# A change to a kernel

A Trainium2 kernel in raw Bass for eight cores. Each change is traced through the code before it is run; then its result is given, and at the end why.

## The inputs

From the reference program:

~~~python
kernel_name = 'mk_cond_seq_d4_seqx_r4_31fcd0'
~~~

The reference program's inputs, by name, type and shape, before any split over the cores:

~~~text
x: float32 [16, 256, 256]
cond_2048: float32 [16, 512]
mask_BxSx1_fk1: float32 [16, 256, 1]
mask_BxS_ff1: float32 [16, 256]
mask_BxS_ik0: int32 [16, 256]
L0_cond_ln_w: float32 [256]
L0_cond_ln_b: float32 [256]
L0_cond_Wq: float32 [256, 256]
L0_cond_bq: float32 [256]
L0_cond_Wk: float32 [256, 256]
L0_cond_bk: float32 [256]
L0_cond_Wv: float32 [256, 256]
L0_cond_bv: float32 [256]
L0_cond_W_emb: float32 [512, 512]
L0_cond_b_emb: float32 [512]
L0_cond_ln2_w: float32 [256]
L0_cond_ln2_b: float32 [256]
L0_cond_W_out: float32 [256, 256]
L0_cond_b_out: float32 [256]
L1_cond_norm_w: float32 [256]
L1_cond_norm_b: float32 [256]
L1_cond_q_w: float32 [256, 256]
L1_cond_q_b: float32 [256]
L1_cond_k_w: float32 [256, 256]
L1_cond_k_b: float32 [256]
L1_cond_v_w: float32 [256, 256]
L1_cond_v_b: float32 [256]
L1_cond_emb_w: float32 [512, 512]
L1_cond_emb_b: float32 [512]
L1_cond_sb_norm_w: float32 [256]
L1_cond_sb_norm_b: float32 [256]
L1_cond_out_w: float32 [256, 256]
L1_cond_out_b: float32 [256]
L2_cond_norm_scale: float32 [256]
L2_cond_norm_bias: float32 [256]
L2_cond_Wq: float32 [256, 256]
L2_cond_bq: float32 [256]
L2_cond_Wk: float32 [256, 256]
L2_cond_bk: float32 [256]
L2_cond_Wv: float32 [256, 256]
L2_cond_bv: float32 [256]
L2_cond_film_emb_W: float32 [512, 512]
L2_cond_film_emb_b: float32 [512]
L2_cond_film_norm_scale: float32 [256]
L2_cond_film_norm_bias: float32 [256]
L2_cond_film_out_W: float32 [256, 256]
L2_cond_film_out_b: float32 [256]
L3_cond_ln_g: float32 [256]
L3_cond_ln_b: float32 [256]
L3_cond_ada_w: float32 [768, 512]
L3_cond_ada_b: float32 [768]
L3_cond_in_proj_w: float32 [1024, 256]
L3_cond_conv_w: float32 [512, 4]
L3_cond_conv_b: float32 [512]
L3_cond_x_proj_w: float32 [96, 512]
L3_cond_dt_proj_w: float32 [512, 64]
L3_cond_dt_proj_b: float32 [512]
L3_cond_A_log: float32 [512, 16]
L3_cond_D_param: float32 [512]
L3_cond_out_proj_w: float32 [256, 512]
~~~

## The kernel

This version passes the check below. Parts that the changes do not touch are left out, as marked.

~~~python
from contextlib import ExitStack
import numpy as np
import concourse.bass as bass
from concourse import mybir
F32 = mybir.dt.float32
BF16 = mybir.dt.bfloat16
I32 = mybir.dt.int32
ALU = mybir.AluOpType
ACT = mybir.ActivationFunctionType
AX = mybir.AxisListType
P = 128
CORES = 8
B, T, D = 2, 256, 256
E = 512
TT = T // P
FT = D // P
KE = E // P
BT = B * T
EPS = 1e-5
LANES = range(B)
LINEAR_STEP = {0: 0, 2: 1}
HEADS = (8, 16, 16)
DI, N, RANK, TAPS = 2 * D, 16, 64, 4
MT = DI // P
# ... lines 25 to 27 left out
BLOCKS = BT // P
SH = HEADS[1]
DH = D // SH
HG = 4
GROUPS_OF_HEADS = SH // HG
HEAD_ROWS = P // HG
MAX_ROW, MASK_ROW = DH, DH + 1
PADDED = GROUPS_OF_HEADS * P
VW = 32
# ... lines 37 to 42 left out
ROWS = {0: ("bq", "bv", "b_out"), 1: ("bv", "b_out"), 2: ("bq", "bv", "b_out")}
class Signal:
    def __init__(self, sem, per=1):
        self.sem, self.per = sem, per
    def nth(self, step, n):
        return step * self.per + n
def wait(eng, signal, step, n=1):
    eng.wait_ge(signal.sem, signal.nth(step, n))
def k_tiles(dram):
    return dram.rearrange("(k p) n -> p k n", p=P)
def columns_of(vectors):
    at, views = 0, {}
# ... lines 55 to 58 left out
def stay_warm(pe, spare, ident, n):
    for _ in range(n):
        pe.matmul(spare[:, 0:P], ident[:], ident[:], start=True, stop=True)
class Persistent:
    def __init__(self, nc, ctx):
        def sb(name, shape, dt=F32):
            return ctx.enter_context(nc.sbuf_tensor(name, shape, dt))
        self.x = sb("x_rows", [P, B * TT, D])
        self.ident = sb("ident", [P, P])
        self.vectors = sb("vectors", [P, VECTOR_COLUMNS])
        self.col = columns_of(self.vectors)
# ... lines 70 to 74 left out
        self.gate = sb("gate", [P, B, D])
# ... lines 76 to 81 left out
        self.eps = sb("eps", [P, TT])
# ... lines 83 to 85 left out
def attention_layers(nc, a, keep):
    used = []
    with ExitStack() as ctx:
        def sb(name, shape, dt=F32):
            return ctx.enter_context(nc.sbuf_tensor(name, shape, dt))
# ... lines 91 to 97 left out
        x, ident, col = keep.x, keep.ident, keep.col
        w = [sb("w0", [P, FT, 4, D]), None, sb("w2", [P, FT, 4, D])]
        Q, K, V, OUT = range(4)
        w_pad, w_vo = sb("w1_padded", [P, FT, 2, PADDED]), sb("w1_vo", [P, FT, 2, D])
        row_store = [sb(f"row_vectors{l}", [P, len(ROWS[l]), D]) for l in range(3)]
        row = [{n: row_store[l][:, i, :] for i, n in enumerate(ROWS[l])} for l in range(3)]
# ... lines 104 to 115 left out
        gate_b = sb("gate_b", [P, D])
        emb_w = [sb(f"emb_w{l}", [P, KE, (3 if l == 3 else 2) * D]) for l in range(4)]
# ... lines 118 to 120 left out
        rows = lanes("rows", [P, TT, D])
        feats = lanes("feats", [P, FT, T])
# ... lines 123 to 127 left out
        q_rows = lanes("q_rows", [P, TT, D])
        q_max = lanes("q_max", [P, TT * max(HEADS)])
        q_rsum = lanes("q_rsum", [P, TT * max(HEADS)])
        q_feats = lanes("q_feats", [P, FT, T])
        v_rows = lanes("v_rows", [P, TT, D])
        v_bias = lanes("v_bias", [P, TT, D])
        att = lanes("att", [P, FT, P])
        y = lanes("y", [P, TT, D])
        mask_pad = lanes("mask_pad", [P, T])
        k_pad = lanes("k_pad", [P, GROUPS_OF_HEADS, T])
# ... lines 138 to 147 stand in the diff
        bank_b = [ctx.enter_context(nc.psum_tensor(f"bank_b_{p}", [P, 1024], F32)) for p in LANES]
# ... lines 149 to 161 stand in the diff
            return bank[:, 0:TT * D].rearrange("p (t f) -> p t f", t=TT)
        def by_group(bank):
# ... lines 164 to 169 stand in the diff
            return x[:, p * TT:(p + 1) * TT, :]
        x_in = [sem(f"x_in{p}") for p in LANES]
        vec_in, cond_in, mask_in = sem("vec_in"), sem("cond_in"), [sem(f"mask_in{l}") for l in range(3)]
# ... lines 173 to 175 left out
        gate_b_in = sem("gate_b_in")
        made, ident_made, filled, keep_made = sem("made"), sem("ident_made"), sem("filled"), sem("keep_made")
        eps_added = [sem(f"eps_added_{p}") for p in LANES]
        cond_ready, emb_rowed, emb_copied, emb_done, mod_step = (
            sem(n) for n in ("cond_ready", "emb_rowed", "emb_copied", "emb_done", "mod_step"))
        pad_made = signals("pad_made")
        gate_done, gate_ready, rate_step = (sem(n) for n in ("gate_done", "gate_ready", "rate_step"))
        N_FILLS = 3 * B
        x_stats, x_rstd, x_normed = signals("x_stats"), signals("x_rstd"), signals("x_normed")
        x_turned, feats_ready = signals("x_turned"), signals("feats_ready")
        v_done, v_read, v_ready = signals("v_done"), signals("v_read"), signals("v_ready")
        y_ready, y_stats, y_rstd, y_normed = signals("y_ready"), signals("y_stats"), signals("y_rstd"), signals("y_normed")
        h_turned, h_ready, out_done = signals("h_turned"), signals("h_ready"), signals("out_done")
        bias_kept = signals("bias_kept")
        bias_added, x_ready = signals("bias_added"), signals("x_ready")
        k_done, k_biased, k_masked, k_exp = signals("k_done"), signals("k_biased"), signals("k_masked"), signals("k_exp")
# ... lines 192 to 194 left out
        q_done, q_read, q_maxed = signals("q_done"), signals("q_read"), signals("q_maxed")
        q_shifted, q_exp = signals("q_shifted"), signals("q_exp")
        q_summed, q_inverted = signals("q_summed"), signals("q_inverted")
        q_turned, q_ready = signals("q_turned"), signals("q_ready")
        att_done, att_ready, y_done = signals("att_done"), signals("att_ready"), signals("y_done")
        key_done, key_ready, query_done, query_ready = (
            signals(n) for n in ("key_done", "key_ready", "query_done", "query_ready"))
        raw_done, max_ready = signals("raw_done"), signals("max_ready")
# ... lines 203 to 217 stand in the diff
            for m in range(FT):
                for k in range(FT):
                    last = pe.matmul(by_feat(bank)[:, m, :], weight[:, k, m * P:(m + 1) * P], source[:, k, :],
                                     start=(k == 0), stop=(k == FT - 1))
            last.then_inc(done.sem, 1)
        MOD_STEPS = 5
        def embed_rows(pe, l):
            pe.wait_ge(cond_ready, 1)
            pe.wait_ge(emb_in[l], 16)
            for k in range(KE):
                last = pe.matmul(emb_bank[l][k * HEAD_ROWS:(k + 1) * HEAD_ROWS, :], cond_wide[:, k, :],
                                 emb_w[l][:, k, 0:2 * D], start=True, stop=True)
            if l == 3:
                for k in range(KE):
                    last = pe.matmul(gate_bank[k * HEAD_ROWS:(k + 1) * HEAD_ROWS, 0:D], cond_wide[:, k, :],
                                     emb_w[l][:, k, 2 * D:3 * D], start=True, stop=True)
            last.then_inc(emb_rowed, 1)
        def embed_columns(pe, l):
            pe.wait_ge(emb_copied, l + 1)
            for m in range(2 * FT):
                last = pe.matmul(emb_ps[l][:, m, :], emb_rows[l][:, m * P:(m + 1) * P], pick[:], start=True, stop=True)
            last.then_inc(emb_done, 1)
        def embed_gate(pe):
            for b in LANES:
                last = pe.matmul(gate_ps[:, b, :], pick_wide[:, b, :], emb_rows[3][:, 2 * D:3 * D], start=True, stop=True)
            last.then_inc(gate_done, 1)
# ... lines 244 to 274 stand in the diff
                wait(pe, k_normed[p] if v_first else k_exp[p], 0 if v_first else i)
                for t in range(TT):
                    for f in range(FT):
                        last = pe.transpose(by_row(bank_b[p])[:, t, f * P:(f + 1) * P],
# ... lines 279 to 285 stand in the diff
                wait(pe, k_ready[p], i)
                for f in range(FT):
                    for t in range(TT):
                        last = pe.matmul(bank_a[p][:, f * P:(f + 1) * P], att_w[p][:, t, f * P:(f + 1) * P],
# ... lines 290 to 296 stand in the diff
                for t in range(TT):
                    for f in range(FT):
                        last = pe.matmul(by_row(bank_b[p])[:, t, f * P:(f + 1) * P], q_feats[p][:, f, t * P:(t + 1) * P],
                                         att[p][:, f, :], start=True, stop=True)
# ... lines 301 to 399 stand in the diff
                for f in range(FT):
                    last = act.activation(feats[p][:, f, :], by_feat(bank_a[p])[:, f, :], ACT.Identity,
                                          bias=col[f"ln_b{l}"][:, f:f + 1], scale=col[f"ln_w{l}"][:, f:f + 1])
                last.then_inc(feats_ready[p].sem, 1)
        def scalar_end(act, l):
            act.wait_ge(mod_step, MOD_STEPS * (l + 1))
# ... lines 406 to 412 stand in the diff
            i = LINEAR_STEP[l]
            for p in LANES:
                wait(act, k_masked[p], i)
                for f in range(FT):
                    last = act.activation(k_feats[p][:, f, :], k_feats[p][:, f, :], ACT.Exp, bias=k_negmax[p][:, f:f + 1],
# ... lines 418 to 422 left out
            act.activation(q_rows[0][:], q_rows[0][:], ACT.Exp).then_inc(q_exp[0].sem, 1)
            for p in LANES:
                wait(act, k_turned[p], i)
                act.activation(k_rows[p][:], by_row(bank_b[p]), ACT.Copy).then_inc(k_ready[p].sem, 1)
            wait(act, q_shifted[1], i)
            act.activation(q_rows[1][:], q_rows[1][:], ACT.Exp).then_inc(q_exp[1].sem, 1)
            for p in LANES:
                wait(act, q_turned[p], i)
                act.activation(q_feats[p][:], by_feat(upper(bank_b[p])), ACT.Copy).then_inc(q_ready[p].sem, 1)
        def copy_rows(act, l):
            act.wait_ge(emb_rowed, l + 1)
            last = act.activation(emb_rows[l][:, 0:2 * D], emb_bank[l], ACT.Copy)
            if l == 3:
                last = act.activation(emb_rows[l][:, 2 * D:3 * D], gate_bank[:, 0:D], ACT.Copy)
            last.then_inc(emb_copied, 1)
        def scalar_softmax(act):
# ... lines 439 to 465 stand in the diff
            dve.tensor_scalar(gain[l][:], emb[l][:, scale, :], 1.0, None, ALU.add).then_inc(mod_step, 1)
            dve.wait_ge(mod_step, n + 2)
            dve.tensor_tensor(keep.mod_scale[l][:], gain[l][:], col[f"mod_w{l}"].unsqueeze(2).broadcast_to([P, FT, B]),
                              ALU.mult).then_inc(mod_step, 1)
            dve.tensor_tensor(gain[l][:], gain[l][:], col[f"mod_b{l}"].unsqueeze(2).broadcast_to([P, FT, B]), ALU.mult)\
               .then_inc(mod_step, 1)
            dve.wait_ge(mod_step, n + 4)
            dve.tensor_tensor(keep.mod_shift[l][:], gain[l][:], emb[l][:, shift, :], ALU.add).then_inc(mod_step, 1)
        def row_stats(dve, p, source, done):
            for t in range(TT):
                dve.bn_stats(stats[p][:, t, :], source[:, t, :])
            dve.drain()
            for t in range(TT):
                last = dve.bn_aggr(mean_var[p][:, t, :], stats[p][:, t, :])
            last.then_inc(done.sem, 1)
        def row_norm(dve, p, l, source, rstd_done, done):
            wait(dve, rstd_done, l)
            for t in range(TT):
                last = dve.tensor_scalar(rows[p][:, t, :], source[:, t, :], mean_var[p][:, t, 0:1], rstd[p][:, t:t + 1],
                                         ALU.subtract, ALU.mult)
# ... lines 486 to 491 stand in the diff
                                   keep_row[l][:, p * TT:(p + 1) * TT].unsqueeze(2).broadcast_to([P, TT, D]), ALU.mult)\
                    .then_inc(bias_kept[p].sem, 1)
        def gpsimd_rstd(pool, l, after):
            for p in LANES:
                if after == "x":
                    row_rstd(pool, p, l, x_stats[p], x_rstd[p], 2 * l + 1)
                else:
                    row_rstd(pool, p, l, y_stats[p], y_rstd[p], 2 * l + 2)
        def row_rstd(pool, p, l, stats_done, done, nth):
            wait(pool, stats_done, l)
# ... lines 502 to 519 stand in the diff
                    row_norm(dve, p, l, y[p], y_rstd[p], y_normed[p])
            else:
                for p in LANES:
                    wait(dve, y_ready[p], l)
                    row_stats(dve, p, y[p], y_stats[p])
                for p in LANES:
# ... lines 526 to 542 stand in the diff
                    dve.tensor_scalar(mask_bias[p][:], key_mask[l][:, p, :], 1.0, 1e6, ALU.subtract, ALU.mult)\
                       .then_inc(mask_made[p].sem, 1)
                else:
                    dve.tensor_scalar(mask_bias[p][:], key_mask[l][:, p, :], 1.0, -1e30, ALU.is_equal, ALU.mult)\
                       .then_inc(mask_made[p].sem, 1)
            for p in LANES:
# ... lines 549 to 553 left out
                last.then_inc(k_biased[p].sem, 1)
                wait(dve, k_biased[p], i)
                dve.tensor_reduce(k_negmax[p][:], k_feats[p][:], AX.X, ALU.max, negate=True).then_inc(k_masked[p].sem, 1)
            for p in LANES:
                wait(dve, q_done[p], i)
                dve.tensor_tensor(q_rows[p][:], by_row(bank_a[p]), row[l]["bq"].unsqueeze(1).broadcast_to([P, TT, D]),
                                  ALU.add).then_inc(q_read[p].sem, 1)
# ... lines 561 to 575 left out
            for p in LANES:
                wait(dve, v_done[p], l)
# ... lines 578 to 583 left out
            for p in LANES:
                wait(dve, att_done[p], i)
                wait(dve, k_inverted[p], i)
                got = bank_a[p][:, 0:FT * P].rearrange("p (f e) -> p f e", e=P)
# ... lines 588 to 607 left out
        def pad_key_mask(dve):
            dve.wait_ge(mask_in[1], 16 * B)
            for p in LANES:
                dve.tensor_scalar(mask_pad[p][:], mask_pad[p][:], 1.0, 1e6, ALU.subtract, ALU.mult).then_inc(pad_made[p].sem, 1)
        def vector_softmax(dve):
            l = 1
            def keys(p):
# ... lines 615 to 662 stand in the diff
                              .broadcast_to([P, TT * SH, DH]), ALU.mult).then_inc(y_ready[p].sem, 1)
        with nc.Block() as block:
            @block.sync
            def _(sp):
                for p in LANES:
                    sp.dma_start(x_lane(p), a["x"][p].rearrange("(t p) d -> p t d", p=P)).then_inc(x_in[p], 16)
                for first in (Q, V):
# ... lines 670 to 672 left out
                sp.dma_start(emb_w[0][:], k_tiles(a["emb_w"][0])).then_inc(emb_in[0], 16)
                sp.dma_start(w_pad[:], a["w1_padded"].rearrange("(k p) m n -> p k m n", p=P)).then_inc(w_in[1], 16)
                sp.dma_start(w_vo[:], a["w1_vo"].rearrange("(k p) m n -> p k m n", p=P)).then_inc(w_in[1], 16)
                sp.dma_start(row_store[1][:], a["rows"][1].partition_broadcast(P)).then_inc(w_in[1], 16)
                for p in LANES:
                    sp.dma_start(mask_pad[p][:], a["mask"][1][p]).then_inc(mask_in[1], 16)
                for l in (1, 2, 3):
                    sp.dma_start(emb_w[l][:], k_tiles(a["emb_w"][l])).then_inc(emb_in[l], 16)
                sp.dma_start(gate_b[:], a["gate_b"].partition_broadcast(P)).then_inc(gate_b_in, 16)
# ... lines 682 to 686 left out
                sp.dma_start(row_store[2][:], a["rows"][2].partition_broadcast(P)).then_inc(w_in[2], 16)
# ... lines 688 to 690 left out
            def _(pool):
# ... lines 692 to 701 left out
                for j in range(KE):
                    pool.memset(cond_wide[:, j, B:HEAD_ROWS], 0.0).then_inc(filled, 1)
# ... lines 704 to 720 left out
                wait(pool, bias_kept[B - 1], 0)
# ... lines 722 to 735 left out
                pool.wait_ge(ident_made, 1)
                make(pool.tensor_tensor(keep.skip[:], ident[:].unsqueeze(1).broadcast_to([P, MT, P]),
                                        col["d"].unsqueeze(2).broadcast_to([P, MT, P]), ALU.mult))
# ... lines 739 to 746 stand in the diff
                pe.wait_ge(ident_made, 1)
                stay_warm(pe, upper(bank_b[0]), ident, 12)
                tensor_begin(pe, 0)
                pe.wait_ge(w0_in[0], 16)
# ... lines 751 to 763 stand in the diff
                tensor_end(pe, 2)
            @block.scalar
            def _(act):
                act.dma_start(keep.vectors[:], a["vectors"]).then_inc(vec_in, 16)
                act.dma_start(row_store[0][:], a["rows"][0].partition_broadcast(P)).then_inc(w_in[0], 16)
# ... lines 769 to 771 left out
                act.wait_ge(cond_in, 16)
                act.wait_ge(filled, KE)
                act.activation(cond_wide[:, :, 0:B], cond[:], ACT.Silu).then_inc(cond_ready, 1)
# ... lines 775 to 791 stand in the diff
                dve.tensor_scalar(keep.decay_rate[:], keep.decay_rate[:], -1.0, None, ALU.mult).then_inc(rate_step, 1)
# ... lines 793 to 799 stand in the diff
                dve.tensor_scalar(keep2[:], keep2_raw[:], 1.0, None, ALU.not_equal).then_inc(keep_made, 1)
# ... lines 801 to 807 stand in the diff
                for p in LANES:
                    wait(dve, x_ready[p], 2)
    nc.all_engine_barrier()
# ... lines 811 to 814 left out
PAIRS = N // 2
LAG = 2
TAIL = 4
def mamba(nc, a, keep, out):
# ... lines 819 to 822 left out
    with ExitStack() as ctx:
        def sb(name, shape, dt=F32):
            return ctx.enter_context(nc.sbuf_tensor(name, shape, dt))
        def ps(name, shape):
            return ctx.enter_context(nc.psum_tensor(name, shape, F32))
        def sem(name):
            return ctx.enter_context(nc.semaphore(name))
        col, ident, x = keep.col, keep.ident, keep.x
# ... lines 831 to 833 left out
        rows = [sb(f"m_rows_{p}", [P, TT, D]) for p in LANES]
        feats = sb("m_feats", [P, FT, BT])
# ... lines 836 to 855 left out
        def bank(i):
# ... lines 857 to 864 left out
        x_stats, x_rstd, x_normed = sem("m_x_stats"), sem("m_x_rstd"), sem("m_x_normed")
        eps_added, gated = sem("m_eps_added"), sem("gated")
        x_turned, feats_ready = sem("m_x_turned"), sem("m_feats_ready")
# ... lines 868 to 881 left out
        out_done, out_ready = sem("m_out_done"), sem("m_out_ready")
# ... lines 883 to 912 left out
        def see_part(eng, b, q):
            j, at = q - (MT - 1) * PAIRS, lane_columns(b)
            return eng.tensor_tensor(seen[q % NS][:, :, at], state[q % NH][:, :, at], c_rep[:, 2 * j:2 * j + 2, at], ALU.mult)
        with nc.Block() as block:
            @block.sync
            def _(sp):
# ... lines 919 to 928 left out
                sp.wait_ge(keep.stored, 16 * B)
            @block.gpsimd
            def _(pool):
                for b in LANES:
                    pool.wait_ge(x_stats, b + 1)
                    pool.tensor_tensor(rstd[b][:], mean_var[b][:, :, 1], keep.eps[:], ALU.add).then_inc(eps_added, 1)
                    pool.wait_ge(eps_added, b + 1)
                    pool.tensor_tensor(rstd[b][:], rstd[b][:], keep.minus_half[:], ALU.pow).then_inc(x_rstd, 1)
# ... lines 937 to 940 left out
                for b in LANES:
                    pool.tensor_tensor(keep.gated_out_w[:, b], keep.out_w[:],
                                       keep.gate[:, b, :].unsqueeze(1).broadcast_to([P, MT, D]), ALU.mult).then_inc(gated, 1)
# ... lines 944 to 966 left out
            def _(pe):
                def project_in(out_tile, e, done):
# ... lines 969 to 971 left out
                    last.then_inc(done, 1)
# ... lines 973 to 991 left out
                def make_inflow(m, i):
# ... lines 993 to 1000 left out
                    for k in range(BLOCKS):
                        for r in range(P // rows_each):
                            at = slice(r * rows_each, (r + 1) * rows_each)
                            tile = (fours if count == 4 else twos)[:, r * BT:(r + 1) * BT]
                            target = tile.rearrange("p (t k j) -> p t k j", k=BLOCKS, j=count)[:, :, k, :]
# ... lines 1006 to 1028 left out
                def turn_y_last(b):
                    m, target = MT - 1, lane_bank[b]
# ... lines 1031 to 1189 left out
            def _(dve):
# ... lines 1191 to 1236 left out
                def scan_part(b, n):
                    s, i, at = (MT - 1) * N + n, group_of(n), lane_columns(b)
# ... lines 1239 to 1286 left out
        keep = Persistent(nc, ctx)
        attention_layers(nc, a, keep)
        mamba(nc, a, keep, out)
def kernel(**inputs):
# ... lines 1291 to 1319 left out
    def padded_mask(m):
        rows = np.ones((len(m), HG, HEAD_ROWS, T), m.dtype)
# ... lines 1322 to 1326 left out
    vector.update(bk0=columns(layer[0]["bk"]), bk2=columns(layer[2]["bk"]), bq1=columns(pad_bias["bq"].reshape(-1)),
                  bk1=columns(pad_bias["bk"].reshape(-1)))
    vector.update(emb_b3=columns(ssm["ada_b"][0:2 * D]), mod_w3=columns(ssm["ln_g"]), mod_b3=columns(ssm["ln_b"]),
                  conv=ssm["conv_w"].reshape(MT, P, TAPS).transpose(1, 0, 2).reshape(P, MT * TAPS),
                  conv_b=columns(ssm["conv_b"]), dt_b=columns(ssm["dt_proj_b"]), d=columns(ssm["D_param"]),
                  a_log=ssm["A_log"].reshape(MT, P, N).transpose(1, 0, 2).reshape(P, MT * N))
# ... lines 1333 to 1339 left out
        "rows": [tensor(f"rows{l}", [np.stack([layer[l][n] for n in ROWS[l]])]) for l in range(3)],
# ... lines 1341 to 1344 left out
        "emb_w": [tensor(f"emb_w{l}", [layer[l]["emb_w"] if l < 3 else ssm["ada_w"].T]) for l in range(4)],
        "gate_b": tensor("gate_b", [ssm["ada_b"][2 * D:3 * D]]),
# ... lines 1347 to 1357 left out
~~~

## The check

Each version is built for the chip and then run in the instruction-level simulator with its race detector on. The run must end, and the outputs must be finite and agree with the reference within bounds. A version can fail by a data race, a semaphore race, a deadlock, NaN or inf, wrong values, a read of memory that it has not written, or a refusal by the build. The simulator fills memory that was never written with NaN and refuses most reads of bytes that still belong to an earlier tile.

## Change 1, to the kernel above

~~~diff
--- before.py
+++ after.py
@@ -138,10 +138,11 @@
         q_pad = lanes("q_pad", [P, GROUPS_OF_HEADS, T])
         negmax = lanes("negmax", [P, TT, GROUPS_OF_HEADS, P])
         flat = [t[:].rearrange(pattern) for t, pattern in
-                ((emb_w[0], "p k n -> p (k n)"), (w[0], "p k m n -> p (k m n)"), (emb_w[1], "p k n -> p (k n)"),
-                 (emb_w[2], "p k n -> p (k n)"))]
+                ((emb_w[0], "p k n -> p (k n)"), (w[0], "p k m n -> p (k m n)"), (emb_w[1], "p k n -> p (k n)"))]
+        warm = sb("warm", [P, TT])
         v_heads = lanes("v_heads", [P, TT, SH, VW])
-        probs = [flat[2 + j].rearrange("p (h s t) -> p h s t", h=HG, s=TT) for j in range(2)]
+        probs = [t[:, at:at + HG * T].rearrange("p (h s t) -> p h s t", h=HG // 2, s=TT)
+                 for t, at in ((flat[0], HG * T), (flat[1], HG * T), (flat[2], 0), (flat[2], HG * T))]
         y_heads = [flat[p][:, 0:HG * T].rearrange("p (g t) -> p g t", t=T) for p in LANES]
         y_rsum = lanes("y_rsum", [P, TT * SH])
         bank_a = [ctx.enter_context(nc.psum_tensor(f"bank_a_{p}", [P, 1024], F32)) for p in LANES]
@@ -149,13 +150,17 @@
         banks = [bank_a, bank_b]
         def upper(bank):
             return bank[:, 512:1024]
-        emb_bank = [upper(bank) for bank in (bank_b[1], bank_a[0], bank_b[0], bank_b[1])]
-        emb_ps = [upper(bank_b[1])[:, i * 2 * FT * B:(i + 1) * 2 * FT * B].rearrange("p (m b) -> p m b", b=B)
-                  for i in (0, 0, 1, 2)]
+        emb_bank = [upper(bank) for bank in (bank_b[1], bank_a[0], bank_b[1], bank_a[0])]
+        emb_ps = [upper(bank)[:, 0:2 * FT * B].rearrange("p (m b) -> p m b", b=B)
+                  for bank in (bank_b[1], bank_b[1], bank_a[0], bank_b[1])]
         gate_bank = upper(bank_a[1])
-        gate_ps = gate_bank.rearrange("p (b d) -> p b d", b=B)
-        score_bank = [(bank_a[p], bank_b[p]) for p in LANES]
-        head_bank = [bank_b[1], bank_a[1]]
+        gate_ps = upper(bank_b[0]).rearrange("p (b d) -> p b d", b=B)
+        key_slot, query_slot = [bank_a[p] for p in LANES], [bank_b[p] for p in LANES]
+        value_slot = [bank_a[1], upper(bank_a[1])]
+        raw_ring = [(bank_a[0], bank_b[0]), (bank_a[1], bank_b[1], bank_a[0])]
+        score_ring = (bank_b[0], bank_a[0], bank_a[1])
+        max_slot = [bank_b[0], bank_b[1]]
+        head_slot, turn_slot = bank_b[1], [bank_a[0], bank_b[1]]
         def by_feat(bank):
             return bank[:, 0:FT * T].rearrange("p (f t) -> p f t", f=FT)
         def by_row(bank):
@@ -164,6 +169,10 @@
             return bank[:].rearrange("p (g t) -> p g t", g=GROUPS_OF_HEADS)
         def by_pair(bank):
             return bank[:].rearrange("p (h s t) -> p h s t", h=HG // 2, s=TT)
+        h_turn = [[by_feat(bank_a[1]), by_feat(upper(bank_a[1]))] if l == 1 else [by_feat(bank_a[p]) for p in LANES]
+                  for l in range(3)]
+        h_out = [[by_row(bank_b[0]), by_row(upper(bank_b[0]))] if l == 1 else [by_row(bank_b[p]) for p in LANES]
+                 for l in range(3)]
         def by_head(rows_tile, heads):
             return rows_tile.rearrange("p t (h e) -> p (t h) e", h=heads)
         def x_lane(p):
@@ -203,15 +212,15 @@
         max_turned, query_shifted = signals("max_turned"), signals("query_shifted")
         scores_done, exp_ready, pv_done = signals("scores_done"), signals("exp_ready"), signals("pv_done")
         yh_ready, yh_turned, y_inverted = signals("yh_ready"), signals("yh_turned"), signals("y_inverted")
-        def turn_rows(pe, bank, source, done):
+        def turn_rows(pe, target, source, done):
             for f in range(FT):
                 for t in range(TT):
-                    last = pe.transpose(by_feat(bank)[:, f, t * P:(t + 1) * P], source[:, t, f * P:(f + 1) * P], ident[:])
+                    last = pe.transpose(target[:, f, t * P:(t + 1) * P], source[:, t, f * P:(f + 1) * P], ident[:])
             last.then_inc(done.sem, 1)
-        def project_rows(pe, bank, source, weight, done):
+        def project_rows(pe, target, source, weight, done):
             for t in range(TT):
                 for k in range(FT):
-                    last = pe.matmul(by_row(bank)[:, t, :], source[:, k, t * P:(t + 1) * P], weight[:, k, :],
+                    last = pe.matmul(target[:, t, :], source[:, k, t * P:(t + 1) * P], weight[:, k, :],
                                      start=(k == 0), stop=(k == FT - 1))
             last.then_inc(done.sem, 1)
         def project_feats(pe, bank, source, weight, done):
@@ -244,31 +253,33 @@
         def tensor_begin(pe, l):
             for p in LANES:
                 wait(pe, x_normed[p], l)
-                turn_rows(pe, bank_a[p], rows[p], x_turned[p])
+                turn_rows(pe, by_feat(bank_a[p]), rows[p], x_turned[p])
+        def turn_normed_y(pe, l, p):
+            wait(pe, y_normed[p], l)
+            turn_rows(pe, h_turn[l][p], rows[p], h_turned[p])
+        def project_h(pe, l, p):
+            wait(pe, h_ready[p], l)
+            project_rows(pe, h_out[l][p], feats[p], w_vo[:, :, 1, :] if l == 1 else w[l][:, :, OUT, :], out_done[p])
         def tensor_end(pe, l):
             for p in LANES:
-                if l == 1 and p == 1:
-                    stay_warm(pe, upper(bank_b[0]), ident, 14)
-                wait(pe, y_normed[p], l)
-                turn_rows(pe, bank_a[p], rows[p], h_turned[p])
-            if l < 2:
+                turn_normed_y(pe, l, p)
+            if l == 0:
                 stay_warm(pe, upper(bank_a[1]), ident, 4)
             for p in LANES:
-                wait(pe, h_ready[p], l)
-                project_rows(pe, bank_b[p], feats[p], w_vo[:, :, 1, :] if l == 1 else w[l][:, :, OUT, :], out_done[p])
+                project_h(pe, l, p)
         def tensor_linear(pe, l):
             i, v_first = LINEAR_STEP[l], l == 2
             for p in LANES:
                 wait(pe, feats_ready[p], l)
                 project_feats(pe, bank_b[p], feats[p], w[l][:, :, K, :], k_done[p])
             for p in LANES:
-                project_rows(pe, bank_a[p], feats[p], w[l][:, :, Q, :], q_done[p])
+                project_rows(pe, by_row(bank_a[p]), feats[p], w[l][:, :, Q, :], q_done[p])
             if l == 0:
                 pe.wait_ge(w0_in[1], 16)
             else:
-                pe.wait_ge(gate_ready, 1)
-            for p in LANES:
-                project_rows(pe, upper(bank_a[p]), feats[p], w[l][:, :, V, :], v_done[p])
+                pe.wait_ge(mod_step, 3 * MOD_STEPS)
+            for p in LANES:
+                project_rows(pe, by_row(upper(bank_a[p])), feats[p], w[l][:, :, V, :], v_done[p])
             if l == 0:
                 embed_rows(pe, 0)
             for p in LANES:
@@ -279,7 +290,7 @@
                                             k_feats[p][:, f, t * P:(t + 1) * P], ident[:])
                 last.then_inc(k_turned[p].sem, 1)
             wait(pe, q_exp[0], i)
-            turn_rows(pe, upper(bank_b[0]), q_rows[0], q_turned[0])
+            turn_rows(pe, by_feat(upper(bank_b[0])), q_rows[0], q_turned[0])
             att_w, att_x = (v_rows, k_rows) if v_first else (k_rows, v_rows)
             for p in LANES:
                 wait(pe, v_ready[p], l)
@@ -290,7 +301,7 @@
                                          att_x[p][:, t, f * P:(f + 1) * P], start=(t == 0), stop=(t == TT - 1))
                 last.then_inc(att_done[p].sem, 1)
             wait(pe, q_exp[1], i)
-            turn_rows(pe, upper(bank_b[1]), q_rows[1], q_turned[1])
+            turn_rows(pe, by_feat(upper(bank_b[1])), q_rows[1], q_turned[1])
             for p in LANES:
                 wait(pe, att_ready[p], i)
                 wait(pe, q_ready[p], i)
@@ -301,99 +312,117 @@
                 last.then_inc(y_done[p].sem, 1)
             if l == 0:
                 embed_columns(pe, 0)
-        def project_padded(pe, p, n, done):
-            bank = score_bank[p][n]
-            for g in range(GROUPS_OF_HEADS):
+            else:
+                embed_rows(pe, 3)
+                embed_columns(pe, 3)
+                embed_gate(pe)
+        PAIRS_OF_HEADS = SH // 2
+        def project_padded(pe, p, target, n, done, halves):
+            for g in range(2 * halves[0], 2 * halves[-1] + 2):
                 for k in range(FT):
-                    last = pe.matmul(by_group(bank)[:, g, :], w_pad[:, k, 1 - n, g * P:(g + 1) * P], feats[p][:, k, :],
+                    last = pe.matmul(by_group(target[p])[:, g, :], w_pad[:, k, 1 - n, g * P:(g + 1) * P], feats[p][:, k, :],
                                      start=(k == 0), stop=(k == FT - 1))
                 if g % 2 == 1:
                     last.then_inc(done[p].sem, 1)
         def head_rows(tile, j, g):
             return tile[j * HEAD_ROWS:(j + 1) * HEAD_ROWS, g, :]
-        def scores(pe, banks_of, left, right, g, done):
+        def scores(pe, slots, left, right, g, done):
             for half in range(TT):
                 for j in range(HG):
-                    last = pe.matmul(by_pair(banks_of[j // 2])[:, j % 2, half, :],
+                    last = pe.matmul(by_pair(slots[j // 2])[:, j % 2, half, :],
                                      head_rows(left, j, g)[:, half * P:(half + 1) * P], head_rows(right, j, g),
                                      start=True, stop=True)
             last.then_inc(done.sem, 1)
-        def raw_scores(pe, p, g, s):
-            scores(pe, score_bank[s], q_pad[p], k_pad[p], g, raw_done[p])
+        def raw_slot(p, u):
+            return raw_ring[p][u % len(raw_ring[p])]
+        def raw_scores(pe, p, g):
+            free = 2 * g + 2 - len(raw_ring[p])
+            if free > 0:
+                wait(pe, max_ready[p], 0, free)
+            scores(pe, [raw_slot(p, 2 * g + i) for i in range(2)], q_pad[p], k_pad[p], g, raw_done[p])
+        def score_unit(p, u):
+            return p * PAIRS_OF_HEADS + u
+        def key_scores(pe, p, g):
+            n = score_unit(p, 2 * g)
+            free = n + 2 - len(score_ring)
+            if free > PAIRS_OF_HEADS:
+                wait(pe, exp_ready[1], 0, free - PAIRS_OF_HEADS)
+            elif free > 0:
+                wait(pe, exp_ready[0], 0, free)
+            scores(pe, [score_ring[(n + i) % len(score_ring)] for i in range(2)], k_pad[p], q_pad[p], g, scores_done[p])
         def turn_max(pe, p):
-            wait(pe, max_ready[p], 0, 2 * GROUPS_OF_HEADS)
+            wait(pe, max_ready[p], 0, PAIRS_OF_HEADS)
             for g in range(GROUPS_OF_HEADS):
                 for half in range(TT):
-                    last = pe.transpose(by_group(bank_a[1])[:, g, half * P:(half + 1) * P], negmax[p][:, half, g, :], ident[:])
+                    last = pe.transpose(by_group(max_slot[p])[:, g, half * P:(half + 1) * P], negmax[p][:, half, g, :], ident[:])
             last.then_inc(max_turned[p].sem, 1)
         def weigh_values(pe, p, g):
+            wait(pe, exp_ready[p], 0, 2 * g + 2)
             for half in range(TT):
                 for j in range(HG):
-                    last = pe.matmul(head_bank[p][j * VW:(j + 1) * VW, g * T:(g + 1) * T], v_heads[p][:, half, g * HG + j, :],
-                                     probs[g % 2][:, j, half, :], start=(half == 0), stop=(half == TT - 1))
+                    last = pe.matmul(by_group(head_slot)[j * VW:(j + 1) * VW, g, :], v_heads[p][:, half, g * HG + j, :],
+                                     probs[score_unit(p, 2 * g + j // 2) % len(probs)][:, j % 2, half, :],
+                                     start=(half == 0), stop=(half == TT - 1))
             last.then_inc(pv_done[p].sem, 1)
-        def key_scores(pe, p, g):
-            if g == 0:
-                wait(pe, query_shifted[p], 0)
-            scores(pe, score_bank[0], k_pad[p], q_pad[p], g, scores_done[p])
         def turn_heads(pe, p):
             wait(pe, yh_ready[p], 0)
             for t in range(TT):
                 for g in range(SH // HG):
-                    last = pe.transpose(head_bank[p][:, (t * 4 + g) * P:(t * 4 + g + 1) * P],
+                    last = pe.transpose(turn_slot[p][:, (t * 4 + g) * P:(t * 4 + g + 1) * P],
                                         y_heads[p][:, g, t * P:(t + 1) * P], ident[:])
             last.then_inc(yh_turned[p].sem, 1)
         def tensor_softmax(pe):
             l = 1
             wait(pe, feats_ready[0], l)
-            project_padded(pe, 0, 0, key_done)
-            project_padded(pe, 0, 1, query_done)
-            for later in (1, 2, 3):
-                embed_columns(pe, later)
-            embed_gate(pe)
+            project_padded(pe, 0, key_slot, 0, key_done, (0, 1))
+            project_padded(pe, 0, query_slot, 1, query_done, (0, 1))
             wait(pe, feats_ready[1], l)
-            pe.wait_ge(gate_ready, 1)
-            project_padded(pe, 1, 0, key_done)
+            project_padded(pe, 1, key_slot, 0, key_done, (0,))
             wait(pe, key_ready[0], 0, GROUPS_OF_HEADS)
             wait(pe, query_ready[0], 0, GROUPS_OF_HEADS)
-            raw_scores(pe, 0, 0, 0)
-            pe.wait_ge(mod_step, 4 * MOD_STEPS)
-            project_padded(pe, 1, 1, query_done)
-            wait(pe, max_ready[0], 0, 2)
-            raw_scores(pe, 0, 1, 0)
+            raw_scores(pe, 0, 0)
+            project_padded(pe, 1, key_slot, 0, key_done, (1,))
+            pe.wait_ge(mod_step, 2 * MOD_STEPS)
+            project_padded(pe, 1, query_slot, 1, query_done, (0,))
+            raw_scores(pe, 0, 1)
+            project_padded(pe, 1, query_slot, 1, query_done, (1,))
+            raw_scores(pe, 0, 2)
             wait(pe, key_ready[1], 0, GROUPS_OF_HEADS)
-            project_rows(pe, bank_a[1], feats[0], w_vo[:, :, 0, :], v_done[0])
-            wait(pe, max_ready[0], 0, 4)
-            raw_scores(pe, 0, 2, 0)
-            project_rows(pe, upper(bank_a[1]), feats[1], w_vo[:, :, 0, :], v_done[1])
-            wait(pe, max_ready[0], 0, 6)
-            raw_scores(pe, 0, 3, 0)
+            for p in LANES:
+                project_rows(pe, by_row(value_slot[p]), feats[p], w_vo[:, :, 0, :], v_done[p])
+                if p == 0:
+                    raw_scores(pe, 0, 3)
             wait(pe, query_ready[1], 0, GROUPS_OF_HEADS)
             for p in LANES:
                 wait(pe, v_ready[p], l)
-            raw_scores(pe, 1, 0, 1)
-            wait(pe, max_ready[0], 0, 8)
-            raw_scores(pe, 1, 1, 0)
-            wait(pe, max_ready[1], 0, 2)
-            raw_scores(pe, 1, 2, 1)
-            wait(pe, max_ready[1], 0, 4)
-            raw_scores(pe, 1, 3, 0)
-            wait(pe, max_ready[1], 0, 6)
+            raw_scores(pe, 1, 0)
             turn_max(pe, 0)
-            wait(pe, max_ready[1], 0, 8)
+            for g in range(1, GROUPS_OF_HEADS):
+                raw_scores(pe, 1, g)
+            wait(pe, query_shifted[0], 0)
+            wait(pe, max_ready[1], 0, PAIRS_OF_HEADS - 2)
             key_scores(pe, 0, 0)
             turn_max(pe, 1)
             for p in LANES:
                 for g in range(GROUPS_OF_HEADS):
-                    wait(pe, exp_ready[p], 0, 2 * (g + 1))
                     if g + 1 < GROUPS_OF_HEADS:
                         key_scores(pe, p, g + 1)
-                    elif p + 1 < B:
-                        key_scores(pe, p + 1, 0)
+                    elif p == 0:
+                        key_scores(pe, 1, 0)
+                    if g == 0:
+                        if p == 0:
+                            wait(pe, query_shifted[1], 0)
+                        else:
+                            wait(pe, yh_ready[0], 0)
+                    if p == 1 and g + 1 == GROUPS_OF_HEADS:
+                        turn_heads(pe, 0)
                     weigh_values(pe, p, g)
-                    if p == 1 and g == 0:
-                        turn_heads(pe, 0)
             turn_heads(pe, 1)
+            for p in LANES:
+                turn_normed_y(pe, l, p)
+                project_h(pe, l, p)
+            embed_rows(pe, 2)
+            embed_columns(pe, 2)
         def scalar_begin(act, l):
             for p in LANES:
                 wait(act, x_turned[p], l)
@@ -406,7 +435,7 @@
             for p in LANES:
                 wait(act, h_turned[p], l)
                 for f in range(FT):
-                    last = act.activation(feats[p][:, f, :], by_feat(bank_a[p])[:, f, :], ACT.Silu,
+                    last = act.activation(feats[p][:, f, :], h_turn[l][p][:, f, :], ACT.Silu,
                                           bias=keep.mod_shift[l][:, f, p:p + 1], scale=keep.mod_scale[l][:, f, p:p + 1])
                 last.then_inc(h_ready[p].sem, 1)
         def scalar_linear(act, l):
@@ -439,27 +468,24 @@
             for p in LANES:
                 for g in range(GROUPS_OF_HEADS):
                     wait(act, query_done[p], 0, g // 2 + 1)
-                    act.activation(q_pad[p][:, g, :], by_group(score_bank[p][1])[:, g, :], ACT.Identity,
+                    act.activation(q_pad[p][:, g, :], by_group(query_slot[p])[:, g, :], ACT.Identity,
                                    bias=col["bq1"][:, g:g + 1]).then_inc(query_ready[p].sem, 1)
-            for p in LANES:
-                for g in range(GROUPS_OF_HEADS):
-                    wait(act, scores_done[p], 0, g + 1)
-                    if g >= 2:
-                        wait(act, pv_done[p], 0, g - 1)
-                    elif p > 0:
-                        wait(act, pv_done[p - 1], 0, g + 3)
-                    for i in range(2):
-                        act.activation(probs[g % 2][:, 2 * i:2 * i + 2], by_pair(score_bank[0][i]), ACT.Exp)\
-                           .then_inc(exp_ready[p].sem, 1)
-                    if g == 0 and p == 1:
-                        wait(act, pv_done[0], 0, GROUPS_OF_HEADS)
-                        act.activation(y_heads[0], by_group(head_bank[0]), ACT.Copy).then_inc(yh_ready[0].sem, 1)
-            wait(act, pv_done[1], 0, GROUPS_OF_HEADS)
-            act.activation(y_heads[1], by_group(head_bank[1]), ACT.Copy).then_inc(yh_ready[1].sem, 1)
+            act.activation(warm[:], keep.eps[:], ACT.Exp)
+            for p in LANES:
+                for u in range(PAIRS_OF_HEADS):
+                    n = score_unit(p, u)
+                    wait(act, scores_done[p], 0, u // 2 + 1)
+                    if n >= PAIRS_OF_HEADS + len(probs):
+                        wait(act, pv_done[1], 0, (u - len(probs)) // 2 + 1)
+                    elif n >= len(probs):
+                        wait(act, pv_done[0], 0, (n - len(probs)) // 2 + 1)
+                    act.activation(probs[n % len(probs)], by_pair(score_ring[n % len(score_ring)]), ACT.Exp)\
+                       .then_inc(exp_ready[p].sem, 1)
+            act.activation(warm[:], keep.eps[:], ACT.Silu)
         def modulate(dve, l):
             shift, scale = (slice(0, FT), slice(FT, 2 * FT)) if l == 3 else (slice(FT, 2 * FT), slice(0, FT))
             n = MOD_STEPS * l
-            dve.wait_ge(emb_done, 1 if l == 0 else 4)
+            dve.wait_ge(emb_done, l + 1)
             dve.tensor_tensor(emb[l][:], emb_ps[l], col[f"emb_b{l}"].unsqueeze(2).broadcast_to([P, 2 * FT, B]), ALU.add)\
                .then_inc(mod_step, 1)
             dve.wait_ge(mod_step, n + 1)
@@ -486,6 +512,10 @@
             last.then_inc(done.sem, 1)
         def gpsimd_bias(pool, l):
             for p in LANES:
+                if l == 1 and p == 0:
+                    wait(pool, key_ready[0], 0, 1)
+                elif l == 2 and p == 0:
+                    wait(pool, k_biased[0], 1)
                 if l > 0:
                     wait(pool, v_ready[p], l - 1)
                 pool.tensor_tensor(v_bias[p][:], row[l]["bv"].unsqueeze(1).broadcast_to([P, TT, D]),
@@ -502,18 +532,29 @@
             pool.tensor_tensor(rstd[p][:], mean_var[p][:, :, 1], keep.eps[:], ALU.add).then_inc(eps_added[p], 1)
             pool.wait_ge(eps_added[p], nth)
             pool.tensor_tensor(rstd[p][:], rstd[p][:], keep.minus_half[:], ALU.pow).then_inc(done.sem, 1)
-        def vector_begin(dve, l):
-            for p in LANES:
-                if l == 0:
-                    dve.wait_ge(x_in[p], 16)
-                else:
-                    wait(dve, x_ready[p], l - 1)
+        def x_norms(dve, l):
+            for p in LANES:
+                row_norm(dve, p, l, x_lane(p), x_rstd[p], x_normed[p])
+        def add_bias(dve, l):
+            for p in LANES:
+                dve.tensor_tensor(x_lane(p), x_lane(p), row[l]["b_out"].unsqueeze(1).broadcast_to([P, TT, D]), ALU.add)\
+                   .then_inc(bias_added[p].sem, 1)
+        def add_x(dve, l, p):
+            wait(dve, out_done[p], l)
+            wait(dve, bias_added[p], l)
+            dve.tensor_tensor(x_lane(p), h_out[l][p], x_lane(p), ALU.add).then_inc(x_ready[p].sem, 1)
+            if l < 2:
+                wait(dve, x_ready[p], l)
                 row_stats(dve, p, x_lane(p), x_stats[p])
-            for p in LANES:
-                row_norm(dve, p, l, x_lane(p), x_rstd[p], x_normed[p])
+        def vector_begin(dve):
+            for p in LANES:
+                dve.wait_ge(x_in[p], 16)
+                row_stats(dve, p, x_lane(p), x_stats[p])
+            x_norms(dve, 0)
         def vector_end(dve, l):
             if l == 1:
                 for p in LANES:
+                    copy_heads(dve, p)
                     divide_heads(dve, p)
                     wait(dve, y_ready[p], l)
                     row_stats(dve, p, y[p], y_stats[p])
@@ -526,17 +567,24 @@
                     row_norm(dve, p, l, y[p], y_rstd[p], y_normed[p])
             if l == 0:
                 modulate(dve, 0)
-            for p in LANES:
-                dve.tensor_tensor(x_lane(p), x_lane(p), row[l]["b_out"].unsqueeze(1).broadcast_to([P, TT, D]), ALU.add)\
-                   .then_inc(bias_added[p].sem, 1)
-            for p in LANES:
-                wait(dve, out_done[p], l)
-                wait(dve, bias_added[p], l)
-                dve.tensor_tensor(x_lane(p), by_row(bank_b[p]), x_lane(p), ALU.add).then_inc(x_ready[p].sem, 1)
+            if l == 2:
+                modulate(dve, 3)
+                dve.wait_ge(gate_done, 1)
+                dve.wait_ge(gate_b_in, 16)
+                dve.tensor_tensor(keep.gate[:], gate_ps, gate_b[:].unsqueeze(1).broadcast_to([P, B, D]), ALU.add)\
+                   .then_inc(gate_ready, 1)
+            if l != 1:
+                add_bias(dve, l)
+            add_x(dve, l, 0)
+            add_x(dve, l, 1)
+            if l < 2:
+                x_norms(dve, l + 1)
         def vector_linear(dve, l):
             i, v_first, heads = LINEAR_STEP[l], l == 2, HEADS[l]
             dh = D // heads
             n_q = TT * heads
+            if l == 2:
+                modulate(dve, 2)
             dve.wait_ge(mask_in[l], 16)
             for p in LANES:
                 if l == 0:
@@ -615,48 +663,46 @@
                 wait(dve, pad_made[p], 0)
                 for g in range(GROUPS_OF_HEADS):
                     wait(dve, key_done[p], 0, g // 2 + 1)
-                    dve.scalar_tensor_tensor(k_pad[p][:, g, :], by_group(score_bank[p][0])[:, g, :], col["bk1"][:, g:g + 1],
+                    dve.scalar_tensor_tensor(k_pad[p][:, g, :], by_group(key_slot[p])[:, g, :], col["bk1"][:, g:g + 1],
                                              mask_pad[p][:], ALU.add, ALU.add).then_inc(key_ready[p].sem, 1)
-            def maxima(p, g, s):
+            def maxima(p, g):
                 wait(dve, raw_done[p], 0, g + 1)
                 spots = negmax[p][:, :, g, :].rearrange("p s (j c) -> p j s c", c=HEAD_ROWS)[:, :, :, MAX_ROW]
                 for i in range(2):
-                    dve.tensor_reduce(spots[:, 2 * i:2 * i + 2, :], by_pair(score_bank[s][i]), AX.X, ALU.max, negate=True)\
+                    dve.tensor_reduce(spots[:, 2 * i:2 * i + 2, :], by_pair(raw_slot(p, 2 * g + i)), AX.X, ALU.max, negate=True)\
                        .then_inc(max_ready[p].sem, 1)
-            def values(p, bank):
+            def values(p):
                 wait(dve, v_done[p], l)
                 wait(dve, bias_kept[p], l)
                 for t in range(TT):
-                    last = dve.scalar_tensor_tensor(v_heads[p][:, t, :, 0:DH], by_row(bank)[:, t, :].rearrange("p (h e) -> p h e", e=DH),
+                    last = dve.scalar_tensor_tensor(v_heads[p][:, t, :, 0:DH], by_row(value_slot[p])[:, t, :].rearrange("p (h e) -> p h e", e=DH),
                                                     keep_row[l][:, p * TT + t:p * TT + t + 1],
                                                     v_bias[p][:, t, :].rearrange("p (h e) -> p h e", e=DH), ALU.mult, ALU.add)
                 last.then_inc(v_ready[p].sem, 1)
             def shift_query(p):
                 wait(dve, max_turned[p], 0)
-                dve.tensor_tensor(q_pad[p][:], by_group(bank_a[1]), q_pad[p][:], ALU.add).then_inc(query_shifted[p].sem, 1)
+                dve.tensor_tensor(q_pad[p][:], by_group(max_slot[p]), q_pad[p][:], ALU.add).then_inc(query_shifted[p].sem, 1)
+            modulate(dve, 1)
+            add_bias(dve, l)
             keys(0)
-            for later in (1, 2, 3):
-                modulate(dve, later)
-            dve.wait_ge(gate_done, 1)
-            dve.wait_ge(gate_b_in, 16)
-            dve.tensor_tensor(keep.gate[:], gate_ps, gate_b[:].unsqueeze(1).broadcast_to([P, B, D]), ALU.add)\
-               .then_inc(gate_ready, 1)
+            maxima(0, 0)
             keys(1)
-            maxima(0, 0, 0)
-            maxima(0, 1, 0)
-            values(0, bank_a[1])
-            maxima(0, 2, 0)
-            values(1, upper(bank_a[1]))
-            maxima(0, 3, 0)
-            maxima(1, 0, 1)
-            maxima(1, 1, 0)
-            maxima(1, 2, 1)
-            maxima(1, 3, 0)
-            for p in LANES:
-                shift_query(p)
+            maxima(0, 1)
+            maxima(0, 2)
+            values(0)
+            maxima(0, 3)
+            values(1)
+            maxima(1, 0)
+            shift_query(0)
+            for g in range(1, GROUPS_OF_HEADS):
+                maxima(1, g)
+            shift_query(1)
+        def copy_heads(dve, p):
+            wait(dve, pv_done[p], 0, GROUPS_OF_HEADS)
+            dve.tensor_copy(y_heads[p], by_group(head_slot)).then_inc(yh_ready[p].sem, 1)
         def divide_heads(dve, p):
             wait(dve, yh_turned[p], 0)
-            got = head_bank[p][:].rearrange("p (n e) -> p n e", e=VW)
+            got = turn_slot[p][:].rearrange("p (n e) -> p n e", e=VW)
             dve.reciprocal(y_rsum[p][:], got[:, :, DH:DH + 1].rearrange("p n e -> p (n e)")).then_inc(y_inverted[p].sem, 1)
             wait(dve, y_inverted[p], 0)
             dve.tensor_tensor(by_head(y[p][:], SH), got[:, :, 0:DH], y_rsum[p][:].unsqueeze(2)
@@ -739,8 +785,8 @@
                 gpsimd_rstd(pool, 1, "y")
                 pool.wait_ge(keep_made, 1)
                 pool.wait_ge(w_in[2], 16 * 2)
+                gpsimd_rstd(pool, 2, "x")
                 gpsimd_bias(pool, 2)
-                gpsimd_rstd(pool, 2, "x")
                 gpsimd_rstd(pool, 2, "y")
             @block.tensor
             def _(pe):
@@ -751,13 +797,12 @@
                 tensor_linear(pe, 0)
                 tensor_end(pe, 0)
                 pe.wait_ge(mod_step, MOD_STEPS)
-                for later in (1, 2, 3):
-                    embed_rows(pe, later)
+                embed_rows(pe, 1)
                 stay_warm(pe, bank_a[1], ident, 8)
+                embed_columns(pe, 1)
                 tensor_begin(pe, 1)
                 pe.wait_ge(w_in[1], 16 * 3)
                 tensor_softmax(pe)
-                tensor_end(pe, 1)
                 tensor_begin(pe, 2)
                 pe.wait_ge(w_in[2], 16 * 2)
                 tensor_linear(pe, 2)
@@ -775,17 +820,18 @@
                 act.activation(keep.decay_rate[:], col["a_log"], ACT.Exp).then_inc(rate_step, 1)
                 scalar_linear(act, 0)
                 scalar_end(act, 0)
-                for later in (1, 2, 3):
-                    copy_rows(act, later)
+                copy_rows(act, 1)
                 scalar_begin(act, 1)
                 scalar_softmax(act)
                 scalar_end(act, 1)
+                copy_rows(act, 2)
                 scalar_begin(act, 2)
                 scalar_linear(act, 2)
+                copy_rows(act, 3)
                 scalar_end(act, 2)
             @block.vector
             def _(dve):
-                vector_begin(dve, 0)
+                vector_begin(dve)
                 dve.wait_ge(vec_in, 16)
                 dve.wait_ge(w_in[0], 16)
                 dve.wait_ge(rate_step, 1)
@@ -793,7 +839,6 @@
                 dve.wait_ge(made, 15)
                 vector_linear(dve, 0)
                 vector_end(dve, 0)
-                vector_begin(dve, 1)
                 pad_key_mask(dve)
                 dve.wait_ge(w_in[1], 16 * 3)
                 dve.wait_ge(mask_in[2], 16 * 2)
@@ -801,7 +846,6 @@
                 dve.wait_ge(filled, KE + N_FILLS)
                 vector_softmax(dve)
                 vector_end(dve, 1)
-                vector_begin(dve, 2)
                 dve.wait_ge(w_in[2], 16 * 2)
                 vector_linear(dve, 2)
                 vector_end(dve, 2)
~~~

### Trace

1. The diff, in order.
- `flat` loses `emb_w[2]`; `warm` `[P, TT]` is new; `probs` becomes four 1024-column slots.
- PSUM maps: `emb_bank`, `emb_ps`, `gate_ps`, `key_slot`, `query_slot`, `value_slot`, `raw_ring`, `score_ring`, `max_slot`, `head_slot`, `turn_slot`, `h_turn`, `h_out`.
- TensorE: `tensor_end` is split; `tensor_linear` waits `mod_step` 15 and runs embedding 3; padded projections go by halves; the score rings are new.
- ScalarE: one exp per unit, two warm activations, embedding copies spread out.
- `modulate` waits `emb_done` `l + 1`.
- Pool: new waits in `gpsimd_bias`; layer 2's rstd precedes its bias.
- VectorE: `add_x` includes the next layer's statistics; bias, modulation, maxima and head copies move.

2. Aliases. `emb_w[0]`, `w[0]` and `emb_w[1]` each hold 2048 columns. `probs` takes 1024:2048 of the first two and both halves of the third; `y_heads` takes 0:1024 of the first two, so nothing overlaps. `emb_w[1]` is last read by `embed_rows(pe, 1)`, and the first exp waits `scores_done` from later on the same TensorE queue. `emb_w[2]`, now needed late, is no longer overlaid. `warm` adds 8 bytes of data per partition; `eps` reached ScalarE's past through rstd, `x_normed` and `x_turned`.

3. Bank geometry. Each `[P, 1024]` tensor is two banks. In `scores`, j = 0, 1, 2, 3 write four different banks, since `h = j % 2` spans 512 columns. The Trainium skill's PSUM page forbids different row tiles writing one bank at once; here each bank has one row tile within one `scores` call. `weigh_values` has K = 128 and differs only by column tile.

4. Layer 0 into 1. `embed_rows(pe, 1)` writes upper a0, whose V data was released by `v_ready[0]`. `embed_columns(pe, 1)` writes upper b1 after `mod_step` 5 and `emb_copied` 2. Keys of lane 0 then write all of a0: `feats_ready[0]` frees the lower bank and `emb_copied` 2 the upper. Queries of lane 0 write b0, released by `x_normed`, which follows both `add_x` calls. Does the lane 1 query overwrite modulation data in b1? `pe.wait_ge(mod_step, 2 * MOD_STEPS)` closes that.

5. Pool order. `gpsimd_bias(pool, 1)` now waits `key_ready[0]`, which follows `x_norms(dve, 1)`, which needs `x_rstd`. Bias ahead of layer 1's x rstd would deadlock. The deciding calls lie in lines 722 to 735, left out, and cannot be counted as a fault. For layer 2 the printed order is rstd, then bias waiting `k_biased[0]` at value 2; VectorE raises that without the bias. No cycle there.

6. Raw scores, lane 0, ring (a0, b0). Waits are `max_ready[0]` 2, 4, 6 for g = 1, 2, 3. VectorE runs keys 0, maxima 0, keys 1, maxima 1, maxima 2, values 0, maxima 3, values 1. Keys 1 needs both halves of `key_done[1]`, issued before `raw_scores(pe, 0, 1)`; both key halves precede the wait, so no cycle. `values(0)` needs `v_done[0]`, projected after `key_ready[1]` reaches 4.

7. Raw scores, lane 1, ring (a1, b1, a0). g = 0 uses a1, b1 after `v_ready` and `query_ready[1]`. g = 1 uses a0, a1 and waits 1; a0 was released by the `max_ready[0]` 8 in `turn_max(pe, 0)`. g = 2 uses b1, a0 with wait 3: units 1 and 2 are read. g = 3 uses a1, b1 with wait 5: units 3 and 4 are read. `turn_max` 0 writes b0, free by then; VectorE meanwhile reads a1 and b1.

8. Key scores, ring (b0, a0, a1). The first pair takes b0, a0 after `query_shifted[0]` and `max_ready[1]` 6; unit 5 was the last in a0. `turn_max(pe, 1)` waits 8 and uses b1; unit 6 in a1 is read by then. n = 2 waits exp 1 and takes a1, b0. n = 6 waits 5 and takes b0, a0 (units 3, 4). n = 8 waits lane 0's 7 and takes a1, b0 (units 5, 6). n = 10 waits lane 1's 1 and takes a0, a1 (units 7, 8). n = 14 waits lane 1's 5 and takes a1, b0 (units 11, 12). The counts match.

9. Probability slots. n = 4 waits `pv_done[0]` 1; n = 7 waits 2; n = 8 waits 3; n = 11 waits 4; n = 12 and 15 wait `pv_done[1]` 1 and 2. Could this lock? `key_scores(pe, 1, 0)` needs exp 7, unit 6, which needs `pv_done[0]` 2, already issued at g = 1. `key_scores(pe, 1, 1)` needs unit 8, hence pv 3, issued at g = 2. Progress continues.

10. Heads. `weigh_values(pe, 0, 0)` writes b1 after `query_shifted[1]`. Lane 1 overwrites it after `yh_ready[0]`, raised by `copy_heads` once `pv_done[0]` is 4. `turn_heads(pe, 0)` writes a0: its last unit is 13, and the preceding `weigh_values(pe, 1, 2)` waited exp 6, exactly unit 13. `turn_heads(pe, 1)` writes b1 after `yh_ready[1]`. VectorE's `divide_heads(0)` precedes `copy_heads(1)`, but its input comes from TensorE without needing lane 1's copy.

11. Layer 1 end. `h_turn` uses a1's two banks and `h_out` b0's two; exp 8 released both. VectorE may read lower b0 while lane 1 fills upper b0: separate banks. `embed_rows(pe, 2)` takes upper b1, read by `divide_heads(1)` before `y_normed[1]`; `embed_columns(pe, 2)` takes upper a0, equally released.

12. Layer 2. Lower banks are freed by `x_normed` and `feats_ready`. V overwrites upper a0 after `mod_step` 15. Embedding 3 takes upper a0 and a1 after `v_ready`, columns take upper b1 after `q_ready[1]`, and the gate takes upper b0 after `q_ready[0]`. ScalarE copies embedding 3 before `scalar_end`, so `modulate(dve, 3)` is fed before `add_x`. The lost `gate_ready` wait leaves VectorE order: `keep.gate` is written before the `x_ready` increments awaited ahead of `nc.all_engine_barrier()`, and VectorE's queue is strict FIFO.

13. Statistics and bias. `add_x` waits `x_ready` before `row_stats`. `rstd` is reused for the next layer only after x statistics, issued after the y normalisation. `eps_added` values still run 1 to 6. Early `add_bias` at layer 1 follows the reads in `x_norms` and precedes `bias_added` in `add_x`. New operands are legal: at most one PSUM tensor input per VectorE instruction, and none on Pool.

14. Weighing. No fault follows from the printed lines. The riskiest new access is `turn_heads(pe, 0)` into a0, closed by `wait(pe, exp_ready[p], 0, 2 * g + 2)` at g = 2. The residual doubt is the unprinted Pool order. The forecast is a pass.

Verdict before the run: it passes the check (chance of passing: 88 in 100).

### Result

The version passed the check. It also gave the right result on a Trainium2 chip.

## Why change 1 passed

A near version failed with a data race:

~~~text
PsumBankConflict: PSUM bank conflict (core 0): PE WRITE(bank_a_0) and the earlier DVE READ(bank_a_0) both use PSUM bank 0, partitions 0-31, and nothing orders them: the earlier instruction is DVE instruction #113 and engine PE is only synchronized with DVE instructions through #112.
Prior Instruction I-1195 : DVE TensorReduce out=[dt.float32@negmax_1_set+336:[[1024, 128], [32, 2], [512, 2]]] in=[dt.float32@bank_a_0_set:[[1024, 128], [256, 4], [1, 256]]] op=AluOpType.max axis=AxisListType.X negate=True  update:S[max_ready_1]++1
[cut]
~~~

From that version to this one:

~~~diff
--- before.py
+++ after.py
@@ -401,4 +401,5 @@
                 raw_scores(pe, 1, g)
             wait(pe, query_shifted[0], 0)
+            wait(pe, max_ready[1], 0, PAIRS_OF_HEADS - 2)
             key_scores(pe, 0, 0)
             turn_max(pe, 1)
~~~

The weakest place is the first `key_scores(pe, 0, 0)`. It writes `score_ring` units 0 and 1, which are `bank_b[0]` and `bank_a[0]`. Its own `free` is 0 + 2 - 3 = -1, so it waits for nothing itself. Lane 1's raw scores put units 2 and 5 in `bank_a[0]`, and VectorE must have read unit 5 first. The last raw wait, at g = 3, is `max_ready[1]` 5, which covers units 0 to 4. `query_shifted[0]` does not help, because `shift_query(0)` stands before lane 1's maxima 1 to 3. The line `wait(pe, max_ready[1], 0, PAIRS_OF_HEADS - 2)` waits for 6, which is unit 5.

The near version lacks only that line. Its message names a PE write of `bank_a_0` against DVE #113, with PE ordered through #112. The output offset `negmax_1_set+336` is 2·128 + 2·32 + 16, so g = 2, i = 1: unit 5.

The deciding rule comes from the message and the Trainium skill's PSUM page: two engines must be ordered on one bank and quadrant. The page calls such an overlap a hardware error. The near version on a chip: not run.

The trace in hindsight. Step 8 decided it: "after `query_shifted[0]` and `max_ready[1]` 6; unit 5 was the last in a0" names the access that the near version leaves open and the line that closes it. Step 7's wait of 5 at g = 3 recounts correctly and shows why the extra wait is needed. Step 14 ranked `turn_heads(pe, 0)` as riskiest instead; its closure by unit 13 also recounts. Step 5 rested on the left-out Pool lines 722 to 735; the result settles that no deadlock lies there.

To carry over. When PSUM banks are re-dealt into rings of different length, check at each hand-over from one ring to the next that the writer waits for the last reader of every bank it takes, since a ring's own reuse waits stop short of its final units.
